# A change to a kernel

A Trainium2 kernel in Tile for eight cores. Each change is traced through the code before it is run; then its result is given, and at the end why.

## The inputs

From the reference program:

~~~python
kernel_name = 'mk_macaron_d1_jaxref_r8_7b8864'
_drawn_inputs = setup_float32
def setup_float32(seed: int=0):
    np.random.seed(seed)
    _w = jnp.asarray
    def _L0_attn_setup():
        import jax, jax.numpy as jnp
        import numpy as np
        B, S, E, H, G = (2, 256, 256, 16, 4)
        D = E // H
        key = jax.random.key(0)
        ks = jax.random.split(key, 7)
        scale = 1.0 / np.sqrt(E)
        x = jax.random.normal(ks[0], (B, S, E), dtype=jnp.float32)
        Wq = jax.random.normal(ks[1], (H, E, D), dtype=jnp.float32) * scale
        bq = jax.random.normal(ks[2], (H, D), dtype=jnp.float32) * 0.02
        Wk = jax.random.normal(ks[3], (G, E, D), dtype=jnp.float32) * scale
        bk = jax.random.normal(ks[4], (G, D), dtype=jnp.float32) * 0.02
        Wv = jax.random.normal(ks[5], (G, E, D), dtype=jnp.float32) * scale
        bv = jax.random.normal(ks[6], (G, D), dtype=jnp.float32) * 0.02
        return {'x': x, 'Wq': Wq, 'bq': bq, 'Wk': Wk, 'bk': bk, 'Wv': Wv, 'bv': bv}
    _L0_attn_in = _L0_attn_setup()
    def _L0_ffn_setup():
        import jax, jax.numpy as jnp
        import numpy as np
        H, I, E = (256, 512, 8)
        B, S = (2, 256)
        key = jax.random.key(0)
        ks = jax.random.split(key, 5)
        scale = 0.02
        return {'hidden_states': jax.random.normal(ks[0], (B, S, H), dtype=jnp.float32), 'router_w': jax.random.normal(ks[1], (H, E), dtype=jnp.float32) * scale, 'gate_w': jax.random.normal(ks[2], (E, H, I), dtype=jnp.float32) * scale, 'up_w': jax.random.normal(ks[3], (E, H, I), dtype=jnp.float32) * scale, 'down_w': jax.random.normal(ks[4], (E, I, H), dtype=jnp.float32) * scale}
    _L0_ffn_in = _L0_ffn_setup()
    _d = {'L0_attn_x': _L0_attn_in['x'], 'L0_attn_Wq': _L0_attn_in['Wq'], 'L0_attn_bq': _L0_attn_in['bq'], 'L0_attn_Wk': _L0_attn_in['Wk'], 'L0_attn_bk': _L0_attn_in['bk'], 'L0_attn_Wv': _L0_attn_in['Wv'], 'L0_attn_bv': _L0_attn_in['bv'], 'L0_ffn_router_w': _L0_ffn_in['router_w'], 'L0_ffn_gate_w': _L0_ffn_in['gate_w'], 'L0_ffn_up_w': _L0_ffn_in['up_w'], 'L0_ffn_down_w': _L0_ffn_in['down_w']}
    _x0 = _d['L0_attn_x']
    _d['L0_attn_x'] = jax.random.normal(jax.random.fold_in(jax.random.key(0), 1), (8, 256, 256), dtype=_x0.dtype)
    del _x0
    return _d
def setup_float32(seed=0):
    import zlib
    import numpy as np
    out = dict(_drawn_inputs(seed))
    spreads = {}
    factors = {'L0_attn_bq': 8.0,
     'L0_attn_bk': 8.0,
     'L0_ffn_router_w': 4.376,
     'L0_ffn_gate_w': 4.08,
     'L0_ffn_up_w': 4.045,
     'L0_ffn_down_w': 4.043}
    for name, (base, spread) in spreads.items():
        noise = np.random.default_rng([zlib.crc32(name.encode()), seed]).standard_normal(out[name].shape)
        drawn = base * np.exp(spread * noise) if base else spread * noise
        out[name] = jnp.asarray(drawn.astype(out[name].dtype))
    for name, factor in factors.items():
        out[name] = (out[name] * factor).astype(out[name].dtype)
    return out
def setup_inputs():
    return {k: jnp.asarray(v).astype(jnp.bfloat16) for k, v in setup_float32(0).items()}
~~~

## The kernel

This version passes the check below.

~~~python
import concourse.bass as bass
from concourse import mybir
from concourse.libnrt import ArmIdentity, get_dma_mask_from_physical
from concourse.replica_groups import get_hbm_peer
F32 = mybir.dt.float32
F16 = mybir.dt.float16
BF = mybir.dt.bfloat16
U32 = mybir.dt.uint32
A = mybir.AluOpType
ACT = mybir.ActivationFunctionType
AX = mybir.AxisListType
E = mybir.EngineType
P = 128
CAP = 64
DEPTH = 4
NE = 8
def input_shard_spec():
    half = ("hbm", None, None)
    return {
        "L0_attn_x": (("core_a", "core_b", "hbm"), None, None),
        "L0_ffn_gate_w": half,
        "L0_ffn_up_w": half,
        "L0_ffn_down_w": half,
    }
def kernel(tc, ins, outs):
    nc = tc.nc
    x_d = ins["L0_attn_x"]
    out_d = outs[0]
    with tc.sbuf_pool(name="w", bufs=1) as wp, tc.sbuf_pool(name="s", bufs=2) as sp, tc.psum_pool(
        name="ps", bufs=4
    ) as pp:
        def pa(dt=F32, n=512, name="pa"):
            return pp.tile([P, n], dt, name=name, tag="pa", bufs=4)
        def pl(k, name="pl"):
            return pp.tile([P, 512], F32, name=name, tag=f"pl{k}", bufs=1)
        x0 = wp.tile([P, 2, 256], BF, name="x0")
        nc.sync.dma_start(out=x0[:], in_=x_d[0].rearrange("(t p) h -> p t h", p=P))
        rwb = wp.tile([P, 2, NE], BF, name="rwb")
        nc.scalar.dma_start(out=rwb[:], in_=ins["L0_ffn_router_w"].rearrange("(p j) e -> p j e", j=2))
        gate = [wp.tile([P, 4, 2, 512], BF, name=f"gate{k}") for k in range(2)]
        up = [wp.tile([P, 4, 2, 512], BF, name=f"up{k}") for k in range(2)]
        down = [wp.tile([P, 4, 4, 256], BF, name=f"down{k}") for k in range(2)]
        sync_dep = mybir.DependencyInfo(mybir.DependencyClass.Sync, mybir.DependencyReason.DATA)
        loads = []
        def load(out, in_):
            d = nc.sync.dma_start(out=out, in_=in_)
            if len(loads) >= DEPTH:
                tc.add_manual_dep(d.ins, loads[-DEPTH].ins.name, sync_dep, reason="pace")
            loads.append(d)
        for i in range(4):
            load(gate[0][:, i], ins["L0_ffn_gate_w"][i].rearrange("(p j) i -> p j i", j=2))
            load(up[0][:, i], ins["L0_ffn_up_w"][i].rearrange("(p j) i -> p j i", j=2))
            load(down[0][:, i], ins["L0_ffn_down_w"][i].rearrange("(c p) h -> p c h", p=P))
        wqc = wp.tile([P, 16, 2, 16], BF, name="wqc")
        wkc = wp.tile([P, 4, 2, 16], BF, name="wkc")
        wv = wp.tile([P, 4, 2, 16], BF, name="wv")
        nc.sync.dma_start(out=wqc[:], in_=ins["L0_attn_Wq"].rearrange("h (p j) d -> p h j d", j=2))
        nc.sync.dma_start(out=wkc[:], in_=ins["L0_attn_Wk"].rearrange("h (p j) d -> p h j d", j=2))
        nc.sync.dma_start(out=wv[:], in_=ins["L0_attn_Wv"].rearrange("h (p j) d -> p h j d", j=2))
        bq4 = wp.tile([P, 4, 32], BF, name="bq4")
        bvr = wp.tile([P, 64], BF, name="bvr")
        onesf = wp.tile([P, P], F32, name="onesf")
        nc.vector.memset(onesf[:], 1.0)
        zer = wp.tile([P, 512], F16, name="zer")
        nc.vector.memset(zer[:], 0.0)
        mones = wp.tile([P, P], BF, name="mones")
        nc.vector.memset(mones[:], -1.0 / 256.0)
        ones16 = wp.tile([P, 256], F16, name="ones16")
        nc.vector.memset(ones16[:], 1.0)
        epst = wp.tile([P, 1], F32, name="epst")
        nc.vector.memset(epst[:], 1e-5)
        def diag(dt, name):
            t = wp.tile([P, P], dt, name=name)
            nc.gpsimd.affine_select(
                out=t[:], in_=onesf[:], pattern=[[-1, P]], compare_op=A.is_equal, fill=0.0, base=0, channel_multiplier=1
            )
            return t
        idb = diag(BF, "idb")
        tri = wp.tile([P, P], F16, name="tri")
        nc.gpsimd.affine_select(
            out=tri[:], in_=onesf[:], pattern=[[1, P]], compare_op=A.is_gt, fill=0.0, base=0, channel_multiplier=-1
        )
        iota8 = wp.tile([P, NE], F32, name="iota8")
        nc.gpsimd.iota(
            iota8[:], pattern=[[1, NE]], base=0, channel_multiplier=0, allow_small_or_imprecise_dtypes=True
        )
        off8 = wp.tile([P, NE], F16, name="off8")
        nc.gpsimd.iota(
            off8[:], pattern=[[2, NE]], base=0, channel_multiplier=0, allow_small_or_imprecise_dtypes=True
        )
        iota_l = wp.tile([P, 12, CAP], F16, name="iota_l")
        for lo, n in ((0, 8), (8, 4)):
            nc.gpsimd.iota(
                iota_l[:, lo : lo + n], pattern=[[256, n], [1, CAP]], base=0, channel_multiplier=0,
                allow_small_or_imprecise_dtypes=True,
            )
            if lo:
                nc.gpsimd.tensor_scalar(
                    out=iota_l[:, lo : lo + n], in0=iota_l[:, 0:n], scalar1=0.0, scalar2=None, op0=A.add
                )
        pid_pool = nc.gpsimd.partition_id()
        iota = wp.tile([P, NE, CAP], F16, name="iota")
        nc.gpsimd.tensor_copy(out=iota[:], in_=iota_l[:, bass.ds(nc.gpsimd.snap((pid_pool % 2) * 4), NE)])
        id16 = diag(F16, "id16")
        idf = diag(F32, "idf")
        keep = wp.tile([P, 4, P], F16, name="keep")
        nc.gpsimd.memset(keep[:], 1.0)
        nc.gpsimd.affine_select(
            out=keep[:], in_=keep[:], pattern=[[0, 4], [1, P]], compare_op=A.is_ge, fill=0.0, base=0,
            channel_multiplier=-1,
        )
        tsel = wp.tile([P, 4, P], F16, name="tsel")
        nc.gpsimd.affine_select(
            out=tsel[:], in_=onesf[:].unsqueeze(1).to_broadcast([P, 4, P]), pattern=[[-1, 4], [0, P]],
            compare_op=A.is_equal, fill=0.0, base=0, channel_multiplier=1,
        )
        nc.gpsimd.memset(bq4[:], 0.0)
        nc.gpsimd.memset(bvr[:], 0.0)
        nc.sync.dma_start(out=bq4[0:4, :, 0:16], in_=ins["L0_attn_bq"].rearrange("(g t) d -> t g d", t=4))
        nc.sync.dma_start(out=bvr[0:1, :], in_=ins["L0_attn_bv"].rearrange("(o g) d -> o (g d)", o=1))
        wq = wp.tile([P, 2, 4, 4, 32], BF, name="wq")
        wk = wp.tile([P, 2, 4, 32], BF, name="wk")
        nc.gpsimd.memset(wq[:], 0.0)
        nc.gpsimd.memset(wk[:], 0.0)
        kbd = wp.tile([P, 4, 256], F16, name="kbd")
        nc.gpsimd.memset(kbd[:], 0.0)
        vau = wp.tile([P, 2, 4, 17], F16, name="vau")
        nc.gpsimd.memset(vau[:], 1.0)
        def pad_attention_weights():
            for j in range(2):
                nc.gpsimd.tensor_copy(
                    out=wq[:, j, :, :, 0:16], in_=wqc[:].rearrange("p (g t) j d -> p j t g d", t=4)[:, j]
                )
                nc.gpsimd.tensor_copy(out=wk[:, j, :, 0:16], in_=wkc[:, :, j])
        rwf = wp.tile([P, 2, NE], F32, name="rwf")
        rwh = wp.tile([P, 2, NE], BF, name="rwh")
        rwl = wp.tile([P, 2, NE], BF, name="rwl")
        def prepare_router():
            ncs_ps = pa(name="ncs_ps")
            for j in range(2):
                nc.tensor.matmul(ncs_ps[:, 0:NE], lhsT=mones[:], rhs=rwb[:, j], start=j == 0, stop=j == 1)
            nc.vector.tensor_tensor(
                out=rwf[:], in0=rwb[:], in1=ncs_ps[:, 0:NE].unsqueeze(1).to_broadcast([P, 2, NE]), op=A.add
            )
            nc.vector.tensor_copy(out=rwh[:], in_=rwf[:])
            nc.vector.tensor_tensor(out=rwl[:], in0=rwf[:], in1=rwh[:], op=A.subtract)
        class Norm:
            def __init__(self):
                self.st = sp.tile([P, 2, 6], F32, name="st")
                self.mv = sp.tile([P, 2, 2], F32, name="mv")
                self.lnv = sp.tile([P, 2], F32, name="lnv")
                self.rstd = sp.tile([P, 2], F32, name="rstd")
                self.nb = sp.tile([P, 2], F32, name="nb")
                self.xn = sp.tile([P, 2, 256], F16, name="xn")
            def bn(self, x, t):
                nc.vector.bn_stats(out=self.st[:, t], in_=x[:, t])
            def aggr(self, t):
                nc.vector.bn_aggr(out=self.mv[:, t], in_=self.st[:, t])
            def stats(self, x, t):
                self.bn(x, t)
                self.aggr(t)
            def scale(self, lo, hi):
                nc.scalar.activation(out=self.lnv[:, lo:hi], in_=self.mv[:, lo:hi, 1], func=ACT.Ln, bias=epst[:])
                nc.scalar.activation(out=self.rstd[:, lo:hi], in_=self.lnv[:, lo:hi], func=ACT.Exp, scale=-0.5)
            def shift(self, t):
                nc.vector.scalar_tensor_tensor(
                    out=self.nb[:, t : t + 1], in0=self.mv[:, t, 0:1], scalar=-1.0, in1=self.rstd[:, t : t + 1],
                    op0=A.mult, op1=A.mult,
                )
            def on_act(self, x, t):
                nc.scalar.activation(
                    out=self.xn[:, t], in_=x[:, t], func=ACT.Identity, scale=self.rstd[:, t : t + 1],
                    bias=self.nb[:, t : t + 1],
                )
            def on_dve(self, x, t):
                nc.vector.tensor_scalar(
                    out=self.xn[:, t], in0=x[:, t], scalar1=self.mv[:, t, 0:1], scalar2=self.rstd[:, t : t + 1],
                    op0=A.subtract, op1=A.mult,
                )
        def warm(wm, n, cols=512):
            for _ in range(n):
                nc.tensor.matmul(wm[:, 0:cols], lhsT=zer[:, 0:P], rhs=zer[:, 0:cols], start=True, stop=True)
        class Route:
            def __init__(self, x, xdt, ident, rws, nrm):
                self.x, self.xdt, self.ident, self.rws, self.nrm = x, xdt, ident, rws, nrm
                self.xT = sp.tile([P, 2, 2, P], xdt, name="xT")
                self.m8 = sp.tile([P, 2, 8], F32, name="m8")
                self.ix = sp.tile([P, 2, 8], U32, name="ix")
                self.oh = sp.tile([P, 2, NE], F16, name="oh")
                self.cj = sp.tile([P, 2, NE], F32, name="cj")
                self.code = sp.tile([P, 2], F32, name="code")
                self.disp = sp.tile([P, 2, NE * CAP], F16, name="disp")
                self.dT = sp.tile([P, 2, 4, P], F16, name="dT")
                self.lg, self.cd = {}, {}
            def room(self, lo, hi, ps=None):
                n = hi - lo
                ps = ps or pa(name="rt_ps")
                self.lg[lo] = ps[:, 0 : n * NE].rearrange("p (t e) -> p t e", t=n)
                self.cd[lo] = ps[:, 256 : 256 + n * NE].rearrange("p (t e) -> p t e", t=n)
            def transpose(self, t, ps, on_act):
                v = ps[:].bitcast(self.xdt)[:, 0:256].rearrange("p (j n) -> p j n", j=2)
                for j in range(2):
                    nc.tensor.transpose(v[:, j], self.x[:, t, bass.ds(j, P, step=2)], self.ident[:])
                if on_act:
                    nc.scalar.copy(out=self.xT[:, t], in_=v)
                else:
                    nc.vector.tensor_copy(out=self.xT[:, t], in_=v)
            def logits(self, lo, hi):
                terms = [(j, rw) for j in range(2) for rw in self.rws]
                for t in range(lo, hi):
                    for i, (j, rw) in enumerate(terms):
                        nc.tensor.matmul(
                            self.lg[lo][:, t - lo], lhsT=self.xT[:, t, j], rhs=rw[:, j], start=i == 0,
                            stop=i == len(terms) - 1,
                        )
            def pick(self, lo, hi):
                for t in range(lo, hi):
                    nc.vector.max(out=self.m8[:, t], in_=self.lg[lo][:, t - lo])
                for t in range(lo, hi):
                    nc.vector.max_index(out=self.ix[:, t], in_max=self.m8[:, t], in_values=self.lg[lo][:, t - lo])
                nc.vector.tensor_tensor(
                    out=self.oh[:, lo:hi], in0=iota8[:].unsqueeze(1).to_broadcast([P, hi - lo, NE]),
                    in1=self.ix[:, lo:hi, 0:1].to_broadcast([P, hi - lo, NE]), op=A.is_equal,
                )
            def rank(self, lo, hi):
                for t in range(lo, hi):
                    cd = self.cd[lo][:, t - lo]
                    nc.tensor.matmul(cd, lhsT=ones16[:, 0:P], rhs=off8[:], start=True, stop=False)
                    for u in range(t):
                        nc.tensor.matmul(cd, lhsT=ones16[:, 0:P], rhs=self.oh[:, u], start=False, stop=False)
                    nc.tensor.matmul(cd, lhsT=tri[:], rhs=self.oh[:, t], start=False, stop=True)
            def codes(self, lo, hi):
                nc.vector.tensor_tensor(out=self.cj[:, lo:hi], in0=self.cd[lo], in1=self.oh[:, lo:hi], op=A.mult)
                nc.vector.tensor_reduce(out=self.code[:, lo:hi], in_=self.cj[:, lo:hi], axis=AX.X, op=A.add)
            def dispatch(self, t, lo, hi):
                nc.vector.tensor_scalar(
                    out=self.disp[:, t, lo:hi], in0=iota[:].rearrange("p e c -> p (e c)")[:, lo:hi],
                    scalar1=self.code[:, t : t + 1], scalar2=None, op0=A.is_equal,
                )
            def slots(self, hf, dst, act):
                cols = slice(hf * 256, hf * 256 + 256)
                ps = [pl(2 * hf + j, name=f"xs_ps{j}") for j in range(2)]
                for j in range(2):
                    for t in range(2):
                        nc.tensor.matmul(
                            ps[j][:, 0:256], lhsT=self.nrm.xn[:, t, bass.ds(j, P, step=2)], rhs=self.disp[:, t, cols],
                            start=t == 0, stop=t == 1,
                        )
                for j in range(2):
                    if j in act:
                        nc.scalar.copy(out=dst[:, j], in_=ps[j][:, 0:256])
                    else:
                        nc.vector.tensor_copy(out=dst[:, j], in_=ps[j][:, 0:256])
            def back(self, t, on_act):
                ps = pa(F16, 1024, name="dT_ps")
                v = ps[:, 0:512].rearrange("p (k n) -> p k n", k=4)
                for k in range(4):
                    nc.tensor.transpose(v[:, k], self.disp[:, t, k * P : (k + 1) * P], id16[:])
                if on_act:
                    nc.scalar.copy(out=self.dT[:, t], in_=v)
                else:
                    nc.vector.tensor_copy(out=self.dT[:, t], in_=v)
            def prob(self):
                mlg = sp.tile([P, 2], F32, name="mlg")
                nc.vector.tensor_tensor(out=mlg[:], in0=self.m8[:, :, 0], in1=self.nrm.rstd[:], op=A.mult)
                th = sp.tile([P, 2], F32, name="th")
                nc.scalar.activation(out=th[:], in_=mlg[:], func=ACT.Tanh, scale=0.5)
                self.sc = sp.tile([P, 2], F32, name="sc")
                nc.vector.tensor_scalar(out=self.sc[:], in0=th[:], scalar1=1.0, scalar2=0.25, op0=A.add, op1=A.mult)
        def gate_up(i, src, col):
            gu_ps = pa(name="gu_ps")
            gu = gu_ps[:].rearrange("p (k m c) -> p k m c", k=2, m=4)
            for k, w in ((0, gate), (1, up)):
                for m in range(4):
                    for j in range(2):
                        nc.tensor.matmul(
                            gu[:, k, m], lhsT=w[i // 4][:, i % 4, j, m * P : (m + 1) * P],
                            rhs=src[:, j, col * CAP : (col + 1) * CAP], start=j == 0, stop=j == 1,
                        )
            sg = sp.tile([P, 4, CAP], F32, name="sg", bufs=3)
            nc.scalar.activation(out=sg[:], in_=gu[:, 0], func=ACT.Silu)
            h = sp.tile([P, 4, CAP], F16, name="h", bufs=8)
            nc.vector.tensor_tensor(out=h[:], in0=sg[:], in1=gu[:, 1], op=A.mult)
            return h
        def ffn_down(k, dst, on_act, pairs):
            y_ps = pl(k, name=f"y_ps{k}")
            for c in range(4):
                for r, i, h in pairs:
                    nc.tensor.matmul(
                        y_ps[CAP * r : CAP * (r + 1), 0:256], lhsT=h[:, c], rhs=down[i // 4][:, i % 4, c], start=c == 0,
                        stop=c == 3,
                    )
            if on_act:
                nc.scalar.copy(out=dst[:], in_=y_ps[:, 0:256])
            else:
                nc.vector.tensor_copy(out=dst[:], in_=y_ps[:, 0:256])
        def unpermute(rt, slots, first, o_ps=None):
            o_ps = o_ps or [pa(name="o_ps") for t in range(2)]
            for k, y in enumerate(slots, first):
                for t in range(2):
                    nc.tensor.matmul(o_ps[t][:, 0:256], lhsT=rt.dT[:, t, k], rhs=y[:], start=k == 0, stop=k == 3)
            return o_ps
        def combine(rt, o_ps, xo, t):
            nc.vector.scalar_tensor_tensor(
                out=xo[:, t], in0=o_ps[t][:, 0:256], scalar=rt.sc[:, t : t + 1], in1=rt.x[:, t], op0=A.mult, op1=A.add
            )
        def first_ffn(x, xo):
            wm = pa(name="wm")
            warm(wm, 4)
            nrm = Norm()
            rt = Route(x, BF, idb, (rwh, rwl), nrm)
            rt.room(0, 2)
            for t in range(2):
                rt.transpose(t, pl(t, name="xT_ps"), True)
            nrm.stats(x, 0)
            prepare_router()
            nrm.stats(x, 1)
            nrm.scale(0, 2)
            nc.scalar.preload_act_table_set("silu_and_others")
            warm(wm, 2, 256)
            rt.logits(0, 2)
            warm(wm, 4, 256)
            rt.pick(0, 2)
            rt.rank(0, 2)
            warm(wm, 2)
            nrm.on_dve(x, 0)
            rt.codes(0, 2)
            nrm.on_dve(x, 1)
            xs = [sp.tile([P, 2, 256], F16, name=f"xs{hf}") for hf in range(2)]
            for t in range(2):
                rt.dispatch(t, 256, 512)
            rt.slots(1, xs[1], (0, 1))
            to_peer((xr[:], xs[1][:], cc.sems[0]))
            cc.wait_inc(cc.sems[0], 16, acquire=[xr[:]])
            for t in range(2):
                rt.dispatch(t, 0, 256)
            rt.slots(0, xs[0], (0,))
            ys = [sp.tile([P, 256], F16, name=f"ys{k}") for k in range(4)]
            h0 = gate_up(0, xs[0], 0)
            h1 = gate_up(1, xs[0], 1)
            h2 = gate_up(2, xs[0], 2)
            ffn_down(0, ys[0], True, [(0, 0, h0), (1, 1, h1)])
            g0 = gate_up(0, xr, 0)
            g1 = gate_up(1, xr, 1)
            g2 = gate_up(2, xr, 2)
            ffn_down(2, ys[2], False, [(0, 0, g0), (1, 1, g1)])
            to_peer((yr[0][:], ys[2][:], cc.sems[1]))
            rt.prob()
            g3 = gate_up(3, xr, 3)
            h3 = gate_up(3, xs[0], 3)
            rt.back(0, False)
            ffn_down(3, ys[3], True, [(0, 2, g2), (1, 3, g3)])
            to_peer((yr[1][:], ys[3][:], cc.sems[2]))
            nc.scalar.preload_act_table_set("natural_log_exp_and_others")
            ffn_down(1, ys[1], False, [(0, 2, h2), (1, 3, h3)])
            rt.back(1, False)
            for i in range(2):
                cc.wait_inc(cc.sems[1 + i], 16, acquire=[yr[i][:]])
            wm = pa(name="wm")
            warm(wm, 1)
            o_ps = unpermute(rt, [ys[0], ys[1], yr[0]], 0)
            warm(wm, 1)
            unpermute(rt, [yr[1]], 3, o_ps)
            return rt, o_ps
        def middle(rt1, o_ps, x, xo, rt2):
            nrm, nrm2 = Norm(), rt2.nrm
            wm = pa(name="wm")
            q_ps = [pl(n, name=f"q_ps{n}") for n in range(2)]
            qv = [q[:].rearrange("p (t n) -> p t n", t=4) for q in q_ps]
            kv = []
            xnT = sp.tile([P, 2, 256], F16, name="xnT")
            qT = sp.tile([P, 2, 4, P], F16, name="qT")
            kT = sp.tile([P, 2, P], F16, name="kT")
            tv = {}
            def biases(n):
                nc.tensor.matmul(
                    qv[n], lhsT=bq4[:].rearrange("p g d -> p (g d)"), rhs=tsel[:], start=True, stop=False
                )
            def turn(t):
                tp = pa(F16, 1024, name="tp")
                tv[t] = tp[:, 0:256].rearrange("p (j n) -> p j n", j=2)
                for j in range(2):
                    nc.tensor.transpose(tv[t][:, j], nrm.xn[:, t, bass.ds(j, P, step=2)], id16[:])
            def turned(t):
                nc.scalar.copy(out=xnT[:, :, t * P : (t + 1) * P], in_=tv[t])
            def project(n):
                cols = slice(n * P, (n + 1) * P)
                ps = pa(name="kv_ps")
                kv.append((ps[:, 0:P], ps[:, P : P + 64].rearrange("p (g d) -> p g d", g=4)))
                for j in range(2):
                    nc.tensor.matmul(
                        kv[n][0], lhsT=wk[:, j].rearrange("p g d -> p (g d)"), rhs=xnT[:, j, cols], start=j == 0, stop=j == 1
                    )
                for t in range(4):
                    for j in range(2):
                        nc.tensor.matmul(
                            qv[n][:, t], lhsT=wq[:, j, t].rearrange("p g d -> p (g d)"), rhs=xnT[:, j, cols], start=False,
                            stop=t == 3 and j == 1,
                        )
                nc.tensor.matmul(kv[n][1], lhsT=ones16[:, 0:P], rhs=bvr[:], start=True, stop=False)
                for j in range(2):
                    nc.tensor.matmul(kv[n][1], lhsT=xnT[:, j, cols], rhs=wv[:, :, j], start=False, stop=j == 1)
            def k_block(g, n):
                nc.vector.tensor_copy(
                    out=kbd[32 * g : 32 * g + 32, g, n * P : (n + 1) * P], in_=kT[32 * g : 32 * g + 32, n]
                )
            def keys(n):
                nc.vector.tensor_copy(out=kT[:, n], in_=kv[n][0])
                k_block(0, n)
            def values(n):
                nc.vector.tensor_copy(out=vau[:, n, :, 0:16], in_=kv[n][1])
                for g in range(1, 4):
                    k_block(g, n)
            pv = [pl(2 + i, name=f"pv{i}") for i in range(2)]
            pvv = [t[:, 0:272].rearrange("p (g t d) -> p g t d", g=4, t=4) for t in pv]
            sps = {}
            def score(g, kt, qt):
                sps[g, kt, qt] = s = pa(name="s")
                nc.tensor.matmul(
                    s[:], lhsT=kbd[:, g, kt * P : (kt + 1) * P], rhs=qT[:, qt].rearrange("p t n -> p (t n)"), start=True,
                    stop=True,
                )
            def soften(g, kt, qt):
                p = sp.tile([P, 4, P], F16, name="p", bufs=6)
                nc.scalar.activation(
                    out=p[:].rearrange("p t n -> p (t n)"), in_=sps[g, kt, qt][:], func=ACT.Exp, scale=0.25
                )
                return p
            def causal(p):
                nc.vector.tensor_tensor(out=p[:], in0=p[:], in1=keep[:], op=A.mult)
            rz = [sp.tile([P, 16], F32, name=f"rz{t}") for t in range(2)]
            tmp = [sp.tile([P, 16, 16], F32, name=f"tmp{t}") for t in range(2)]
            def finish(t):
                ov = pv[t][:, 0:272].rearrange("p (h d) -> p h d", d=17)
                nc.vector.reciprocal(out=rz[t][:], in_=ov[:, :, 16])
                nc.vector.tensor_tensor(
                    out=tmp[t][:], in0=ov[:, :, 0:16], in1=rz[t][:].unsqueeze(2).to_broadcast([P, 16, 16]), op=A.mult
                )
                nc.vector.tensor_tensor(
                    out=xo[:, t], in0=tmp[t][:].rearrange("p h d -> p (h d)"), in1=x[:, t], op=A.add
                )
            biases(0)
            biases(1)
            warm(wm, 4)
            combine(rt1, o_ps, x, 0)
            nrm.stats(x, 0)
            combine(rt1, o_ps, x, 1)
            nrm.scale(0, 1)
            nrm.on_dve(x, 0)
            nrm.stats(x, 1)
            turn(0)
            turned(0)
            nrm.scale(1, 2)
            warm(wm, 1)
            project(0)
            nrm.on_dve(x, 1)
            keys(0)
            nc.scalar.copy(out=qT[:, 0], in_=qv[0])
            warm(wm, 1, 256)
            turn(1)
            turned(1)
            values(0)
            score(0, 0, 0)
            score(1, 0, 0)
            score(2, 0, 0)
            def attend0(g):
                for t in range(4):
                    nc.tensor.matmul(pvv[0][:, g, t], lhsT=p[g][:, t], rhs=vau[:, 0, g], start=True, stop=True)
            p = {0: soften(0, 0, 0), 1: soften(1, 0, 0), 2: soften(2, 0, 0)}
            causal(p[0])
            project(1)
            keys(1)
            nc.scalar.copy(out=qT[:, 1], in_=qv[1])
            causal(p[1])
            values(1)
            causal(p[2])
            score(3, 0, 0)
            p[3] = soften(3, 0, 0)
            causal(p[3])
            score(0, 1, 1)
            attend0(0)
            pc = {0: soften(0, 1, 1)}
            causal(pc[0])
            score(0, 0, 1)
            attend0(1)
            pb = {0: soften(0, 0, 1)}
            score(1, 1, 1)
            attend0(2)
            score(1, 0, 1)
            attend0(3)
            finish(0)
            def attend1(g):
                for t in range(4):
                    nc.tensor.matmul(pvv[1][:, g, t], lhsT=pc[g][:, t], rhs=vau[:, 1, g], start=True, stop=False)
                    nc.tensor.matmul(pvv[1][:, g, t], lhsT=pb[g][:, t], rhs=vau[:, 0, g], start=False, stop=True)
            for g in range(1, 4):
                pc[g] = soften(g, 1, 1)
                causal(pc[g])
                if g == 3:
                    rt2.pick(0, 1)
                if g < 3:
                    score(g + 1, 1, 1)
                attend1(g - 1)
                pb[g] = soften(g, 0, 1)
                if g < 3:
                    score(g + 1, 0, 1)
                if g == 1:
                    rt2.transpose(0, pl(0, name="xT_ps"), False)
                    nrm2.stats(xo, 0)
                    wm = pl(2, name="wm")
                if g == 2:
                    rt2.room(0, 1, pl(1, name="rt_ps"))
                    rt2.logits(0, 1)
                if g < 3:
                    warm(wm, 1)
            attend1(3)
            rt2.rank(0, 1)
            warm(wm, 3)
            finish(1)
        def second_ffn(rt, xo):
            nrm, x = rt.nrm, rt.x
            rt.room(1, 2)
            rt.transpose(1, pl(0, name="xT_ps"), True)
            nrm.stats(x, 1)
            rt.codes(0, 1)
            rt.dispatch(0, 0, 512)
            wm = pa(name="wm")
            warm(wm, 2, 256)
            rt.logits(1, 2)
            nrm.scale(0, 2)
            nc.scalar.preload_act_table_set("silu_and_others")
            nrm.on_dve(x, 0)
            rt.pick(1, 2)
            rt.back(0, True)
            warm(wm, 3, 256)
            rt.rank(1, 2)
            warm(wm, 4, 256)
            nrm.on_dve(x, 1)
            rt.codes(1, 2)
            xs = [sp.tile([P, 2, 256], F16, name=f"xs{hf}") for hf in range(2)]
            rt.dispatch(1, 0, 512)
            rt.slots(0, xs[0], (0,))
            rt.slots(1, xs[1], (0,))
            rt.back(1, False)
            hh = []
            ys = [sp.tile([P, 256], F16, name=f"ys{k}") for k in range(4)]
            def dn(k):
                ffn_down(k, ys[k], k != 3, [(0, 2 * k, hh[2 * k]), (1, 2 * k + 1, hh[2 * k + 1])])
            for i in range(NE):
                hh.append(gate_up(i, xs[i // 4], i % 4))
                if i == 2:
                    rt.prob()
                if i == 5:
                    dn(0)
            dn(1)
            dn(2)
            dn(3)
            o_ps = unpermute(rt, ys, 0)
            for t in range(2):
                combine(rt, o_ps, xo, t)
        x1 = wp.tile([P, 2, 256], F32, name="x1")
        x2 = wp.tile([P, 2, 256], F32, name="x2")
        x3 = wp.tile([P, 2, 256], BF, name="x3")
        xr = wp.tile([P, 2, 256], F16, name="xr")
        yr = [wp.tile([P, 256], F16, name=f"yr{i}") for i in range(2)]
        ev = [wp.tile([P, 8, 256], BF, name=f"ev{t}") for t in range(2)]
        root = {(a.node_id_4, a.logical): a.pa for a in (ArmIdentity(k, n=512) for k in range(512)) if a.logical % 8 == 0}
        with tc.collective(
            replica_groups=[list(range(8))], shared_outs=[t[:] for t in (xr, *yr, *ev, gate[1], up[1], down[1])], sems=11
        ) as cc:
            def to_peer(*moves):
                for arm in tc.SwitchCoreId([E.Pool], n=128):
                    peer = get_hbm_peer(arm.pa)
                    for dst, src, sem in moves:
                        cc.remote_dma(
                            dst, src, remote_sem=sem, pid=peer.peer_pid, routing_id=peer.peer_routing_id,
                            dma_engine_mask=peer.peer_dma_mask,
                        )
            with tc.manual_schedule(engines={E.PE, E.Activation, E.DVE, E.Pool}):
                nc.scalar.preload_act_table_set("natural_log_exp_and_others")
                rt1, o_ps = first_ffn(x0, x1)
                pad_attention_weights()
                to_peer(
                    *[
                        (w[1][:, i], w[0][:, i], cc.sems[3 + i])
                        for i in range(4)
                        for w in (gate, up, down)
                    ]
                )
                for i in range(4):
                    cc.wait_inc(cc.sems[3 + i], 48, acquire=[w[1][:, i] for w in (gate, up, down)])
                rt2 = Route(x2, F32, idf, (rwf,), Norm())
                middle(rt1, o_ps, x1, x2, rt2)
                second_ffn(rt2, x3)
            for arm in tc.SwitchCoreId([E.Pool, E.SP], n=256):
                rank = arm.logical % 8
                to = root[arm.node_id_4, arm.logical - rank]
                mask = get_dma_mask_from_physical(arm.pa.phys, to.phys)
                if rank:
                    for t in range(2):
                        cc.remote_dma(
                            ev[t][:, rank], x3[:, t], remote_sem=cc.sems[7 + 2 * t + (rank > 3)], pid=to.pnc,
                            routing_id=to.rid, dma_engine_mask=mask,
                        )
                else:
                    for t in range(2):
                        nc.sync.dma_start(out=out_d[0, t * P : (t + 1) * P, :], in_=x3[:, t])
                    for t in range(2):
                        rows = slice(t * P, (t + 1) * P)
                        for far, r in ((0, slice(1, 4)), (1, slice(4, 8))):
                            cc.wait_inc(cc.sems[7 + 2 * t + far], 32 if far else 48, acquire=[ev[t][:, r]])
                            nc.sync.dma_start(out=out_d[r, rows, :].rearrange("r p h -> p r h"), in_=ev[t][:, r])
~~~

## The check

Each version is built for the chip and then run in the instruction-level simulator with its race detector on. The run must end, and the outputs must be finite and agree with the reference within bounds. A version can fail by a data race, a semaphore race, a deadlock, NaN or inf, wrong values, a read of memory that it has not written, or a refusal by the build. The simulator fills memory that was never written with NaN and refuses most reads of bytes that still belong to an earlier tile. Tile gives a tile its slot at its first write; tiles of one tag take their slots in the order in which the code first writes them, while other ready work may be reordered; a deadlock over slots is found when the kernel is built.

## Change 1, to the kernel above

~~~diff
--- before.py
+++ after.py
@@ -6,6 +6,7 @@
 F16 = mybir.dt.float16
 BF = mybir.dt.bfloat16
 U32 = mybir.dt.uint32
+I32 = mybir.dt.int32
 A = mybir.AluOpType
 ACT = mybir.ActivationFunctionType
 AX = mybir.AxisListType
@@ -67,6 +68,8 @@
         nc.vector.memset(mones[:], -1.0 / 256.0)
         ones16 = wp.tile([P, 256], F16, name="ones16")
         nc.vector.memset(ones16[:], 1.0)
+        big16 = wp.tile([P, P], F16, name="big16")
+        nc.gpsimd.memset(big16[:], 64.0)
         epst = wp.tile([P, 1], F32, name="epst")
         nc.vector.memset(epst[:], 1e-5)
         def diag(dt, name):
@@ -150,7 +153,6 @@
                 self.mv = sp.tile([P, 2, 2], F32, name="mv")
                 self.lnv = sp.tile([P, 2], F32, name="lnv")
                 self.rstd = sp.tile([P, 2], F32, name="rstd")
-                self.nb = sp.tile([P, 2], F32, name="nb")
                 self.xn = sp.tile([P, 2, 256], F16, name="xn")
             def bn(self, x, t):
                 nc.vector.bn_stats(out=self.st[:, t], in_=x[:, t])
@@ -162,16 +164,6 @@
             def scale(self, lo, hi):
                 nc.scalar.activation(out=self.lnv[:, lo:hi], in_=self.mv[:, lo:hi, 1], func=ACT.Ln, bias=epst[:])
                 nc.scalar.activation(out=self.rstd[:, lo:hi], in_=self.lnv[:, lo:hi], func=ACT.Exp, scale=-0.5)
-            def shift(self, t):
-                nc.vector.scalar_tensor_tensor(
-                    out=self.nb[:, t : t + 1], in0=self.mv[:, t, 0:1], scalar=-1.0, in1=self.rstd[:, t : t + 1],
-                    op0=A.mult, op1=A.mult,
-                )
-            def on_act(self, x, t):
-                nc.scalar.activation(
-                    out=self.xn[:, t], in_=x[:, t], func=ACT.Identity, scale=self.rstd[:, t : t + 1],
-                    bias=self.nb[:, t : t + 1],
-                )
             def on_dve(self, x, t):
                 nc.vector.tensor_scalar(
                     out=self.xn[:, t], in0=x[:, t], scalar1=self.mv[:, t, 0:1], scalar2=self.rstd[:, t : t + 1],
@@ -362,6 +354,174 @@
             warm(wm, 1)
             unpermute(rt, [yr[1]], 3, o_ps)
             return rt, o_ps
+        class Wide:
+            def __init__(self):
+                self.rz = [wp.tile([P, 16], F32, name=f"rz{t}") for t in range(2)]
+                self.bad = wp.tile([P, 2, 16], F16, name="bad")
+                self.most = wp.tile([1, 1], I32, name="most")
+            def sums(self, t):
+                c = sp.tile([P, 16], F32, name="rzc")
+                nc.gpsimd.tensor_scalar(
+                    out=c[:], in0=self.rz[t][:], scalar1=1.0 / 60000.0, scalar2=512.0, op0=A.max, op1=A.min
+                )
+                d = sp.tile([P, 16], F32, name="rzd")
+                nc.gpsimd.tensor_tensor(out=d[:], in0=c[:], in1=self.rz[t][:], op=A.subtract)
+                nc.gpsimd.tensor_scalar(out=self.bad[:, t], in0=d[:], scalar1=0.0, scalar2=0.0, op0=A.is_equal, op1=A.is_equal)
+            def count(self, ps, rts):
+                for k, rt in enumerate(rts):
+                    for t in range(2):
+                        nc.tensor.matmul(
+                            ps[:, k * NE : (k + 1) * NE], lhsT=ones16[:, 0:P], rhs=rt.oh[:, t], start=t == 0, stop=t == 1
+                        )
+                n = len(rts) * NE
+                nc.tensor.matmul(
+                    ps[:, n : n + 32], lhsT=big16[:], rhs=self.bad[:].rearrange("p t h -> p (t h)"), start=True, stop=True
+                )
+                nc.vector.tensor_reduce(out=self.most[:], in_=ps[0:1, 0 : n + 32], axis=AX.X, op=A.max)
+            def load(self):
+                return nc.values_load(self.most[0:1, 0:1], min_val=0, max_val=16384)
+        def wide_path(xs, xo):
+            x = wp.tile([P, 2, 256], F32, name="wx")
+            xnT = wp.tile([P, 2, 256], F16, name="wxnT")
+            negm = wp.tile([P, P], F32, name="negm")
+            nc.gpsimd.memset(negm[:], 0.0)
+            nc.gpsimd.affine_select(
+                out=negm[:], in_=negm[:], pattern=[[-1, P]], compare_op=A.is_ge, fill=-3e38, base=0, channel_multiplier=1
+            )
+            nc.vector.tensor_copy(out=x[:], in_=xs[:])
+            def norm():
+                nrm = Norm()
+                for t in range(2):
+                    nrm.stats(x, t)
+                nrm.scale(0, 2)
+                for t in range(2):
+                    nrm.on_dve(x, t)
+                for t in range(2):
+                    tp = pa(F16, 1024, name="tp")
+                    tv = tp[:, 0:256].rearrange("p (j n) -> p j n", j=2)
+                    for j in range(2):
+                        nc.tensor.transpose(tv[:, j], nrm.xn[:, t, bass.ds(j, P, step=2)], id16[:])
+                    nc.vector.tensor_copy(out=xnT[:, :, t * P : (t + 1) * P], in_=tv)
+                return nrm
+            def ffn(acc):
+                rt = Route(x, F32, idf, (rwf,), norm())
+                rt.room(0, 2)
+                for t in range(2):
+                    rt.transpose(t, pl(t, name="xT_ps"), True)
+                rt.logits(0, 2)
+                rt.pick(0, 2)
+                rt.prob()
+                oh = sp.tile([P, 2, 12], F32, name="ohw")
+                for t in range(2):
+                    for lo, n in ((0, 8), (8, 4)):
+                        nc.vector.tensor_scalar(
+                            out=oh[:, t, lo : lo + n], in0=rt.oh[:, t, 0:n], scalar1=rt.sc[:, t : t + 1], scalar2=None,
+                            op0=A.mult,
+                        )
+                w = sp.tile([P, 2, NE], F32, name="ww")
+                for t in range(2):
+                    nc.gpsimd.tensor_copy(out=w[:, t], in_=oh[:, t, bass.ds(nc.gpsimd.snap((pid_pool % 2) * 4), NE)])
+                if acc is not x:
+                    nc.vector.tensor_copy(out=acc[:], in_=x[:])
+                for hf in range(2):
+                    with tc.For_i(0, 4, 1) as i:
+                        h = sp.tile([P, 4, 256], F16, name="wh")
+                        for m in range(4):
+                            gu = [pl(k, name="wgu") for k in range(2)]
+                            for k, ww in enumerate((gate[hf], up[hf])):
+                                for j in range(2):
+                                    nc.tensor.matmul(
+                                        gu[k][:, 0:256], lhsT=ww[:, bass.ds(i, 1), j, m * P : (m + 1) * P],
+                                        rhs=xnT[:, j], start=j == 0, stop=j == 1,
+                                    )
+                            sg = sp.tile([P, 256], F32, name="wsg")
+                            nc.scalar.activation(out=sg[:], in_=gu[0][:, 0:256], func=ACT.Silu)
+                            nc.vector.tensor_tensor(out=h[:, m], in0=sg[:], in1=gu[1][:, 0:256], op=A.mult)
+                        for t in range(2):
+                            y = pl(2 + t, name="wy")
+                            for c in range(4):
+                                nc.tensor.matmul(
+                                    y[:, 0:256], lhsT=h[:, c, t * P : (t + 1) * P], rhs=down[hf][:, bass.ds(i, 1), c],
+                                    start=c == 0, stop=c == 3,
+                                )
+                            nc.vector.scalar_tensor_tensor(
+                                out=acc[:, t], in0=y[:, 0:256], scalar=w[:, t, bass.ds(i + 4 * hf, 1)], in1=acc[:, t],
+                                op0=A.mult, op1=A.add,
+                            )
+            def attention():
+                norm()
+                with tc.For_i(0, 4, 1) as g:
+                    kv = pl(2, name="wkv")
+                    for j in range(2):
+                        nc.tensor.matmul(
+                            kv[0:16, 0:256], lhsT=wkc[:, bass.ds(g, 1), j], rhs=xnT[:, j], start=j == 0, stop=j == 1
+                        )
+                    for n in range(2):
+                        dst = kv[:, 256 + 16 * n : 272 + 16 * n]
+                        nc.tensor.matmul(dst, lhsT=ones16[:, 0:P], rhs=bvr[:, bass.ds(g * 16, 16)], start=True, stop=False)
+                        for j in range(2):
+                            nc.tensor.matmul(
+                                dst, lhsT=xnT[:, j, n * P : (n + 1) * P], rhs=wv[:, bass.ds(g, 1), j], start=False, stop=j == 1
+                            )
+                    kT = sp.tile([16, 256], F32, name="wkT")
+                    nc.vector.tensor_copy(out=kT[:], in_=kv[0:16, 0:256])
+                    v = sp.tile([P, 2, 16], F16, name="wvv")
+                    nc.vector.tensor_copy(out=v[:], in_=kv[:, 256:288].rearrange("p (n d) -> p n d", n=2))
+                    for t in range(4):
+                        q_ps = pl(0, name="wq_ps")
+                        for n in range(2):
+                            dst = q_ps[0:16, n * P : (n + 1) * P]
+                            nc.tensor.matmul(dst, lhsT=bq4[:, bass.ds(g, 1), 0:16], rhs=tsel[:, t], start=True, stop=False)
+                            for j in range(2):
+                                nc.tensor.matmul(
+                                    dst, lhsT=wqc[:, bass.ds(g * 4 + t, 1), j], rhs=xnT[:, j, n * P : (n + 1) * P],
+                                    start=False, stop=j == 1,
+                                )
+                        qT = sp.tile([16, 256], F32, name="wqT")
+                        nc.vector.tensor_copy(out=qT[:], in_=q_ps[0:16, 0:256])
+                        for n in range(2):
+                            keys = (n + 1) * P
+                            s_ps = pl(1, name="ws")
+                            nc.tensor.matmul(
+                                s_ps[:, 0:keys], lhsT=qT[:, n * P : (n + 1) * P], rhs=kT[:, 0:keys], start=True, stop=True
+                            )
+                            s = sp.tile([P, 256], F32, name="wsc")
+                            if n:
+                                nc.scalar.copy(out=s[:, 0:P], in_=s_ps[:, 0:P])
+                            nc.vector.tensor_tensor(
+                                out=s[:, n * P : keys], in0=s_ps[:, n * P : keys], in1=negm[:], op=A.add
+                            )
+                            nm = sp.tile([P, 2], F32, name="wnm")
+                            nc.vector.tensor_reduce(out=nm[:, 0:1], in_=s[:, 0:keys], axis=AX.X, op=A.max)
+                            nc.vector.tensor_scalar(
+                                out=nm[:, 1:2], in0=nm[:, 0:1], scalar1=-0.25, scalar2=None, op0=A.mult
+                            )
+                            pr = sp.tile([P, 256], F16, name="wpr")
+                            z = sp.tile([P, 2], F32, name="wz")
+                            nc.scalar.activation(
+                                out=pr[:, 0:keys], in_=s[:, 0:keys], func=ACT.Exp, scale=0.25, bias=nm[:, 1:2],
+                                accum_out=z[:, 0:1],
+                            )
+                            nc.vector.reciprocal(out=z[:, 1:2], in_=z[:, 0:1])
+                            tp = pl(3, name="wtp")[:].bitcast(F16)
+                            for k in range(n + 1):
+                                nc.tensor.transpose(tp[:, k * P : (k + 1) * P], pr[:, k * P : (k + 1) * P], id16[:])
+                            pT = sp.tile([P, 256], F16, name="wpT")
+                            nc.scalar.copy(out=pT[:, 0:keys], in_=tp[:, 0:keys])
+                            o_ps = pl(3, name="wo")
+                            for k in range(n + 1):
+                                nc.tensor.matmul(
+                                    o_ps[:, 0:16], lhsT=pT[:, k * P : (k + 1) * P], rhs=v[:, k], start=k == 0, stop=k == n
+                                )
+                            cols = bass.ds(g * 64 + t * 16, 16)
+                            nc.vector.scalar_tensor_tensor(
+                                out=x[:, n, cols], in0=o_ps[:, 0:16], scalar=z[:, 1:2], in1=x[:, n, cols], op0=A.mult,
+                                op1=A.add,
+                            )
+            ffn(x)
+            attention()
+            ffn(x)
+            nc.vector.tensor_copy(out=xo[:], in_=x[:])
         def middle(rt1, o_ps, x, xo, rt2):
             nrm, nrm2 = Norm(), rt2.nrm
             wm = pa(name="wm")
@@ -428,7 +588,7 @@
                 return p
             def causal(p):
                 nc.vector.tensor_tensor(out=p[:], in0=p[:], in1=keep[:], op=A.mult)
-            rz = [sp.tile([P, 16], F32, name=f"rz{t}") for t in range(2)]
+            rz = wide.rz
             tmp = [sp.tile([P, 16, 16], F32, name=f"tmp{t}") for t in range(2)]
             def finish(t):
                 ov = pv[t][:, 0:272].rearrange("p (h d) -> p h d", d=17)
@@ -517,7 +677,9 @@
             rt2.rank(0, 1)
             warm(wm, 3)
             finish(1)
-        def second_ffn(rt, xo):
+            for t in range(2):
+                wide.sums(t)
+        def second_ffn(rt1, rt):
             nrm, x = rt.nrm, rt.x
             rt.room(1, 2)
             rt.transpose(1, pl(0, name="xT_ps"), True)
@@ -542,6 +704,7 @@
             rt.slots(0, xs[0], (0,))
             rt.slots(1, xs[1], (0,))
             rt.back(1, False)
+            wide.count(pl(3, name="cnt_ps"), (rt1, rt))
             hh = []
             ys = [sp.tile([P, 256], F16, name=f"ys{k}") for k in range(4)]
             def dn(k):
@@ -550,14 +713,15 @@
                 hh.append(gate_up(i, xs[i // 4], i % 4))
                 if i == 2:
                     rt.prob()
+                if i == 3:
+                    most = wide.load()
                 if i == 5:
                     dn(0)
             dn(1)
             dn(2)
             dn(3)
-            o_ps = unpermute(rt, ys, 0)
-            for t in range(2):
-                combine(rt, o_ps, xo, t)
+            return most, unpermute(rt, ys, 0)
+        wide = Wide()
         x1 = wp.tile([P, 2, 256], F32, name="x1")
         x2 = wp.tile([P, 2, 256], F32, name="x2")
         x3 = wp.tile([P, 2, 256], BF, name="x3")
@@ -591,7 +755,12 @@
                     cc.wait_inc(cc.sems[3 + i], 48, acquire=[w[1][:, i] for w in (gate, up, down)])
                 rt2 = Route(x2, F32, idf, (rwf,), Norm())
                 middle(rt1, o_ps, x1, x2, rt2)
-                second_ffn(rt2, x3)
+                most, o_ps = second_ffn(rt1, rt2)
+                with tc.If(most > CAP) as cmp:
+                    wide_path(x0, x3)
+                with cmp.Else():
+                    for t in range(2):
+                        combine(rt2, o_ps, x3, t)
             for arm in tc.SwitchCoreId([E.Pool, E.SP], n=256):
                 rank = arm.logical % 8
                 to = root[arm.node_id_4, arm.logical - rank]
~~~

### Trace

1. The hunks, in the diff's order.
   - `I32` is defined.
   - `big16`: [P,128] F16 in `wp`, 256 B, memset to 64.0 on Pool.
   - `nb`, `shift` and `on_act` leave `Norm`.
   - `Wide`: `rz0/rz1`, `bad` and `most` in `wp`; `rzc/rzd` in `sp`; methods `sums`, `count`, `load`.
   - `wide_path`: `wx`, `wxnT`, `negm` in `wp`; many `w*` tags in `sp`; tags `pa` and `pl0..pl3`; two kinds of `For_i`.
   - `middle`: `rz = wide.rz`, and `wide.sums(t)` at its end.
   - `second_ffn(rt1, rt)`: `count` in `pl3`, `load` at i == 3; it returns `most` and `o_ps` without the combine.
   - Main body: `tc.If(most > CAP)` around `wide_path`, with `combine` in `Else`.
   No semaphore of `cc` changes.

2. Removed members. Is `nb`, `shift` or `on_act` still called? Every normalisation in the printed code is `nrm.on_dve(...)` or `nrm2.stats`; no call to the removed methods remains. Closed.

3. `wide` is used in closures of `middle` and `second_ffn`, but `wide = Wide()` stands after them. It stands before `first_ffn` is called, so the closures find it. `Wide.__init__` only makes tiles and needs `wp`, which exists.

4. `rz`. Formerly it was an `sp` tile per call; now `wp` with bufs=1. `middle` runs once. `finish(t)` writes `rz[t]` whole by `nc.vector.reciprocal(out=rz[t][:], ...)` and multiplies by it, then `sums(t)` reads it on Pool. Pool reads SBUF only, since `rz`, `c` and `d` are all SBUF. Each is [P,16], one partition per lane, so no Q7 core reads another core's partitions.

5. `sums` by value. For rz = 0.05: c = 0.05, d = 0, `is_equal` 0 gives 1, and 1 `is_equal` 0 gives 0, so `bad` = 0. For rz = 1000: c = 512, d = -488, giving 0 and then 1. Both halves of `bad` [P,2,16] are written, t = 0 and 1. The lower bound is a reciprocal sum of 1/60000 and the upper 512. A causal row has between 1 and 256 exponentials with scores scaled by 0.25, so ordinary inputs stay inside.

6. `count`. With `rts` = (rt1, rt), k = 0 writes columns 0:8 and k = 1 writes 8:16, each a group of two matmuls with start at t == 0. Then `ps[:, 16:48]` takes `big16` against `bad` viewed [P,32]. The reduce reads `ps[0:1, 0:48]`, and all 48 columns are written. Groups in one bank are opened one after the other, and each finishes before the next start. The Trainium skill's PSUM page says a start clears bits over the bank but not data, so finished columns survive.

7. Do the `oh` tiles still hold their data? Tag `oh` has bufs=2; rt1 and rt2 are its first two tiles. rt1 is written by `pick(0, 2)`; rt2 by `pick(0, 1)` in `middle` and `pick(1, 2)` in `second_ffn`, both before `count`. The third and fourth `oh` come in `wide_path`, after the count. Both reads see live data.

8. Slot `pl3`. `slots(1, ...)` makes xs_ps in `pl2` and `pl3`; j = 0 is emptied on ScalarE and j = 1 on VectorE. PE order is then `back(1)`, `count`, `gate_up(0)`. The count waits for the VectorE copy of `pl3`, which stands in VectorE order before the `back` copy and the reduce. `y_ps3` is written later by `dn(3)` and waits for the reduce, long since issued. PE → VectorE → PE has no backward edge: no cycle.

9. `most`. An F32 PSUM row is reduced by max into a [1,1] int32 tile. Is this a low-precision accumulation? The op is max, no sum, and the values are counts up to 256 or 64·128 = 8192, below 2^24 and exact in int32. 8192 is also under `max_val=16384`. Whether the builder objects to int32 output here is not in the printed lines; the accumulator-read rule for int32 on the Trainium skill's scalar-operand page concerns another instruction.

10. `load` at i == 3. Each engine reads `most` only after the reduce; nothing before the reduce on VectorE, nor `count` on PE, depends on a later instruction. Pool must have finished `sums` first, and they precede the load in its order. SP's transfers that feed compute were needed already by then.

11. Which branch is taken? The passing code ranks into 64 slots per expert: `code` is 256e + rank and `iota` holds 256e + 0..63, so a token of rank 64 or more gets no FFN output. That code agrees with the reference, so counts above 64 are improbable: the mean is 256/8 = 32. `bad` is 0 by step 5. The `Else` is expected on every core, and it does the same `combine` for t = 0, 1 into `x3`.

12. Live tiles across the If. `Else` reads `o_ps` (two `pa` slots of 4), `rt2.sc` (tag `sc`, bufs=2) and `rt2.x` = x2 in `wp`. Does `wide_path` need more slots than remain? `pa`: per `ffn`, `tp` twice and `rt_ps` once, each released after its copy or pick; two free slots serve. `sc`: the first `ffn` takes the slot freed by rt1 after `combine(rt1, ...)` in `middle`. The second `ffn` needs one while `rt2.sc` is held. The first `ffn`'s `sc` was last read by the `ohw` scaling, so its slot is back in the free pool. Slots come from a free pool, so this closes; strict rotation would have wanted rt2's slot and deadlocked. `m8`, `ix`, `rstd` and `xT` of rt2 have no reader in `Else`.

13. `wide_path` loops. FFN trip i = 0, m = 0: `wgu` in `pl0` and `pl1`, read by Silu and the multiply; m = 1 takes them afterwards. `wy` takes `pl2` and `pl3` for t = 0, 1. Trip 3 reads `gate[hf][:, 3]`, in range; weight column `i + 4*hf` ends at 7 of 8. Attention with g = 3, t = 3: `g*4+t` = 15 of 16, and columns 240:256 of 256. `wkv` uses columns 0:256 then 256:288 of 512. `wtp` and `wo` share `pl3`, and `wtp` is emptied into `wpT` before `wo` is written.

14. Operand legality there. `wkT` and `wqT` are both F32; gate and up are BF against F16 as elsewhere; transposes go F16 to an F16 view. Every VectorE op has at most one PSUM tensor input: `ws` with `negm`, `wgu` with `wsg`, `wy` with `acc`. `wsc` is fully written before the reduce: 0:128 for n = 0, and 0:128 plus 128:256 for n = 1. `oh` in `ffn` fills 12 columns, and ds(0 or 4, 8) stays inside. The register-indexed stationary operands `ww[:, bass.ds(i, 1), j, ...]` have a unit middle dimension; whether the builder takes that shape is not shown.

15. Weights and constants read in `wide_path`: `wqc`, `wkc`, `wv`, `bq4` and `bvr` are in `wp`, bufs=1, never reused. `gate[1]` and its like were acquired by the `cc.wait_inc` calls before `middle`. Unused `cj`, `code`, `disp` and `dT` of the new Routes are never written and so take no slot.

16. After the If, the final transfers read `x3`, written in either branch. `tc.If` is scheduled as one unit, and the sends follow it with the ordinary dependency on `x3`. The semaphores `cc.sems[7..10]` keep their counts. SBUF growth is some 16 KiB over roughly 110 KiB, far from the limit.

17. Weighing. No certain fault was found. The riskiest new access is the use of `rt2.sc` and `o_ps` past `wide_path`, closed by the free pool in step 12. What remains is builder acceptance: the int32 reduce, and dynamic operands inside nested `For_i` and `If`. The forecast is a pass with the `Else` taken; a refusal by the build is the next possibility.

Verdict before the run: it passes the check (chance of passing: 72 in 100).

### Result

The version passed the check.

## Why change 1 passed

A near version deadlocked:

~~~text
concourse.bass_interp.DeadlockException: Deadlock detected!
Tile wgu_3110 (needed by I-3097, BassTileLoopBlock from kernel.py::427) is waiting for a slot of tag 'pa' of pool 'ps' (bufs=4); only 2 of that tag's slots are held (by o_ps_3017, o_ps_3018), but this control-flow block can't start until as many are free as its body uses.
If the tiles on a line above must be live at the same time, raise bufs= for their tag or give some of them another tag.
Core 0, ins I-3158, BassTileLoopBlock from kernel.py::427 deadlocked waiting for instruction I-3157, InstTensorScalarPtr from kernel.py::447 to complete in instruction I-3158
[cut]
~~~

From that version to this one:

~~~diff
--- before.py
+++ after.py
@@ -428,5 +428,5 @@
                         h = sp.tile([P, 4, 256], F16, name="wh")
                         for m in range(4):
-                            gu = [pa(name="wgu") for _ in range(2)]
+                            gu = [pl(k, name="wgu") for k in range(2)]
                             for k, ww in enumerate((gate[hf], up[hf])):
                                 for j in range(2):
@@ -439,5 +439,5 @@
                             nc.vector.tensor_tensor(out=h[:, m], in0=sg[:], in1=gu[1][:, 0:256], op=A.mult)
                         for t in range(2):
-                            y = pl(t, name="wy")
+                            y = pl(2 + t, name="wy")
                             for c in range(4):
                                 nc.tensor.matmul(
@@ -469,5 +469,5 @@
                     nc.vector.tensor_copy(out=v[:], in_=kv[:, 256:288].rearrange("p (n d) -> p n d", n=2))
                     for t in range(4):
-                        q_ps = pl(t % 2, name="wq_ps")
+                        q_ps = pl(0, name="wq_ps")
                         for n in range(2):
                             dst = q_ps[0:16, n * P : (n + 1) * P]
@@ -482,5 +482,5 @@
                         for n in range(2):
                             keys = (n + 1) * P
-                            s_ps = pa(name="ws")
+                            s_ps = pl(1, name="ws")
                             nc.tensor.matmul(
                                 s_ps[:, 0:keys], lhsT=qT[:, n * P : (n + 1) * P], rhs=kT[:, 0:keys], start=True, stop=True
@@ -504,5 +504,5 @@
                             )
                             nc.vector.reciprocal(out=z[:, 1:2], in_=z[:, 0:1])
-                            tp = pa(F16, 1024, name="wtp")
+                            tp = pl(3, name="wtp")[:].bitcast(F16)
                             for k in range(n + 1):
                                 nc.tensor.transpose(tp[:, k * P : (k + 1) * P], pr[:, k * P : (k + 1) * P], id16[:])
~~~

The tightest place is the wide path's FFN loop. While it is scheduled, `o_ps` from `unpermute(rt, ys, 0)` is still live, because `Else` reads it in `combine(rt2, o_ps, x3, t)`. So two of the four `pa` slots stay held across the whole `If` body.

In the near version, `gu = [pa(name="wgu") for _ in range(2)]` made the loop use `pa`. The message says `wgu_3110` waits for tag `pa`, "only 2 of that tag's slots are held (by o_ps_3017, o_ps_3018)", and the block "can't start until as many are free as its body uses". The rule, which comes from the message, is that a control-flow block that uses none of the tiles holding a tag's slots needs all the slots of that tag that its body uses free at entry. Two free slots were evidently not enough; the body makes eight `wgu` tiles over four `m`.

In this version `gu = [pl(k, name="wgu") for k in range(2)]` moves them to `pl0` and `pl1`, and `y = pl(2 + t, name="wy")` to `pl2` and `pl3`. Those slots are free: `y_ps0` to `y_ps3` have been copied into `ys`, no later tile of the second FFN uses them, and the wide path's own `xT_ps` in `pl0` and `pl1` is copied into `xT` ahead of the loop. `ws` and `wtp` left `pa` in the same way for the attention loop; no separate run tests that loop.

On a chip. No chip run of this version is shown, and a pass in the simulator leaves that open.

The trace in hindsight. The forecast was right. Step 12 came nearest: it names `o_ps` as holding two of four `pa` slots and finds that "two free slots serve". That holds for `tp` and `rt_ps`, which lie outside the loops. Step 13 walks the loop's `pl` slots but never asks whether they are free when the block starts, the rule of the message. One clause of step 14 is false: "transposes go F16 to an F16 view" does not hold for `rt.transpose` in the wide path's `ffn`, which turns F32 data into an F32 view with `idf`; source and view still agree in dtype. Step 16's SBUF figures are low: a recount of the tiles gives about 18 KiB over about 125 KiB, which is still far from the limit. Step 9's int32 reduce and the register-indexed operands of step 14 were left open as builder doubts; the pass settles both for the build. Step 11 rests on expected counts, not on a recount of the data: which branch ran is likely, not shown. Step 12's free-pool claim for `sc` is how Tile hands out slots; the pass agrees with it.

To carry over. When a loop is added inside an If while tiles made before it are read in the Else, count per tag the slots those tiles hold and check that the slots for the tiles that the loop body makes are all free at its entry.
